# A change to a kernel

A Trainium2 kernel in raw Bass. Each change is traced through the code before it is run; then its result is given, and at the end why.

## The inputs

The reference program's inputs, by name, type and shape:

~~~text
x: float32 [3125, 96]
src: int32 [50000]
dst: int32 [50000]
edge_attr_32: float32 [50000, 32]
L0_gnn_W: float32 [3, 96, 96]
L0_gnn_att_src: float32 [3, 4, 24]
L0_gnn_att_dst: float32 [3, 4, 24]
L0_gnn_bias: float32 [3, 96]
L1_gnn_We: float32 [32, 96]
L1_gnn_be: float32 [96]
L1_gnn_W1: float32 [96, 96]
L1_gnn_b1: float32 [96]
L1_gnn_W2: float32 [96, 96]
L1_gnn_b2: float32 [96]
L1_gnn_gamma: float32 [96]
L1_gnn_beta: float32 [96]
L2_gnn_qW: float32 [96, 96]
L2_gnn_kW: float32 [96, 96]
L2_gnn_vW: float32 [96, 96]
~~~

## The kernel

This version passes the check below. Parts that the changes do not touch are left out, as marked.

~~~python
import concourse.bass as bass
from concourse import mybir
from contextlib import ExitStack
P = 128
N, E, D, EA = 3125, 50000, 96, 32
NB = (N + P - 1) // P
NLAST = N - (NB - 1) * P
EP, EJ = 125, 400
NCH = 416
SLOTS = NCH * P
ROWS = SLOTS + 3 * EJ
NOKEY = 4095
BS, BPB = 102, 5
BIG = 1e30
NTILE = 48
KL = 4
NWL = 21
GL, H, C_H = 3, 4, 24
NP = NB * P
GR = NCH // 4
K_STEPS, ALPHA, BETA = 10, 0.1, 0.9
THETA = BETA ** K_STEPS + ALPHA * sum(BETA ** i for i in range(K_STEPS))
def build(nc, x, src, dst, attr, W, att_src, att_dst, bias, We, be, W1, b1, W2, b2, gamma, beta, qW, kW, vW, out):
    f32, i32, bf16, f16 = mybir.dt.float32, mybir.dt.int32, mybir.dt.bfloat16, mybir.dt.float16
    ALU, ACT, AX = mybir.AluOpType, mybir.ActivationFunctionType, mybir.AxisListType
    ctx = ExitStack()
    with ctx:
        pb = lambda n, s, d: ctx.enter_context(nc.psum_tensor(n, s, d))
        sem = lambda n: ctx.enter_context(nc.semaphore(n))
        at = [(nc.sbuf_base + 31) // 32 * 32]
        def sb(name, shape, dt, region=at):
            size = 1
            for s in shape[1:]:
                size *= s
            size *= {f32: 4, i32: 4, bf16: 2, f16: 2}[dt]
            t = nc.alloc_sbuf_tensor_at(name, shape, dt, offset=region[0])
            region[0] += (size + 31) // 32 * 32
            assert region[0] <= nc.sbuf_usable_end, (name, region[0])
            return t
        rows_dst = nc.dram_tensor("rows_dst", [ROWS, 2 + EA], f32)
        rows_src = nc.dram_tensor("rows_src", [ROWS, 2], f32)
        cnt_d = nc.dram_tensor("cnt_d", [NB, P, N], bf16)
        low_d = nc.dram_tensor("low_d", [NB, P, N], bf16)
        far_d = nc.dram_tensor("far_d", [NB, P, N], bf16)
# ... lines 45 to 89 left out
        S = sb("S", [P, NB * (NCH + 4)], f32, so)
# ... lines 91 to 95 left out
        X = sb("X", [P, NB, D], f32, top)
        Y = sb("Y", [P, NB, D], f32, top)
# ... lines 98 to 113 left out
        Q = (N + 3) // 4
# ... lines 115 to 119 left out
        OHB = [sb(f"OHB{k}", [P, 4, P], bf16, pa) for k in range(4)]
        OH = [sb(f"OH{k}", [P, 4, P], f32, pa) for k in range(4)]
        OHT = [sb(f"OHT{k}", [P, 4, P], f32, pa) for k in range(2)]
        M = [sb(f"M{k}", [P, 4, BS], f32, pa) for k in range(2)]
        Z = [sb(f"Z{k}", [P, 4, D], f32, pa) for k in range(2)]
        z4 = [sb(f"z4{k}", [P, 4, 3, H], f32, pa) for k in range(2)]
        G = [sb(f"G{k}", [P, 4, 2 * D], f32, pa) for k in range(4)]
        AR = [sb(f"AR{k}", [P, 4, 2 + EA], f32, pa) for k in range(4)]
# ... lines 128 to 132 left out
        GT = sb("GT", [P, NB, D + H], f32, pa)
        asrow = sb("asrow", [P, H, N], f32, pa)
        GT2 = sb("GT2", [P, NB, 2 * D], f32, [pb1[0]])
        T = sb("T", [P, NB, D], f32, pb1)
        C = sb("C", [P, NB, NP], bf16, pl3)
        U = [sb(f"U{k}", [P, NB, 3, D], bf16, pl3) for k in range(2)]
# ... lines 139 to 152 left out
        ps = pb("ps", [P, 8, 512], f32)
# ... lines 154 to 164 left out
        S_x, S_w, S_wl, S_np, S_ne, S_tabw, S_ready = (sem(n) for n in ("S_x", "S_w", "S_wl", "S_np", "S_ne", "S_tabw", "S_ready"))
# ... lines 166 to 171 left out
        S_adm, S_flag, S_fl, S_C, S_u, S_y3, S_low, S_lowu, S_out, S_one = (sem(n) for n in (
            "S_adm", "S_flag", "S_fl", "S_C", "S_u", "S_y3", "S_low", "S_lowu", "S_out", "S_one"))
        S_st, S_rtq, S_rtd = sem("S_st"), sem("S_rtq"), sem("S_rtd")
        S_cz, S_ohf = sem("S_cz"), sem("S_ohf")
        tab_d = nc.dram_tensor("tab_d", [NP, D + H], f32)
        x1_d = nc.dram_tensor("x1_d", [NP, D], f32)
        kv_d = nc.dram_tensor("kv_d", [NP, 2 * D], f32)
        S_tick = {e: sem("S_tick_" + e) for e in ("pool", "act", "dve", "pe", "sp")}
        def hold(eng, name, s, value):
            eng.wait_ge(s, value)
            eng.sem_inc(S_tick[name], 1)
        def acc_done(gg):
            return gg + 3
        def msg_done(gg):
            return gg + 5
        def max_done(bb, quarter):
            return bb * (4 * H) + (quarter * H + 5 * H)
        S_pl = sem("S_pl")
        block = ctx.enter_context(nc.Block())
        NF = 8
        FC = NCH // NF
        TW = 20
        NT = EJ // TW
        @block.sync
        def _(sp):
# ... lines 197 to 211 left out
            with sp.Fori(0, NB) as b:
                sp.wait_ge(S_ctab, b * 3 + 4)
                sp.dma_start(cnt_d[bass.ds(b, 1), :, :].rearrange("a p n -> p (a n)"), cnt_b[:]).then_inc(S_cout, 16)
                sp.wait_ge(S_ctab, b * 3 + 6)
                sp.dma_start(far_d[bass.ds(b, 1), :, :].rearrange("a p n -> p (a n)"), far_b[:]).then_inc(S_fout, 16)
                sp.wait_ge(S_lowb, b + 2)
                sp.dma_start(low_d[bass.ds(b, 1), :, :].rearrange("a p n -> p (a n)"), low_b[:]).then_inc(S_lout, 16)
            sp.wait_ge(S_ready, 1)
            sp.dma_start(X[0:NLAST, NB - 1, :], x[(NB - 1) * P:N, :]).then_inc(S_wl, 16)
# ... lines 221 to 234 left out
            with sp.Fori(0, GL) as l:
                sp.wait_ge(S_ne, l * NTILE + 20)
                sp.dma_start(tab_d.rearrange("(b p) w -> p b w", p=P), GT[:]).then_inc(S_tabw, 16)
                with sp.Fori(0, NB) as b:
                    for k in range(4):
                        sp.wait_ge(S_max, max_done(l * NB + b - 1, k))
                        w = min(Q, N - k * Q)
                        sp.dma_start(far[k][:, 0:w], far_d[bass.ds(b, 1), :, k * Q:k * Q + w].rearrange("a p n -> p (a n)")).then_inc(S_far[k], 16)
            sp.wait_ge(S_x, GL + 2)
            sp.dma_start(x1_d.rearrange("(b p) w -> p b w", p=P), X[:]).then_inc(S_tabw, 16)
            with sp.Fori(0, GR // 4) as it:
                for k in range(4):
                    sp.wait_ge(S_tr, GL * GR + it * 4 + (k - 3))
                    sp.dma_start(AR[k][:], view[:, bass.ds(it * 16 + 4 * k, 4), :]).then_inc(S_ar[k], 16)
            sp.wait_ge(S_ne, GL * NTILE + 21 + 7 + 25)
            sp.dma_start(kv_d.rearrange("(b p) w -> p b w", p=P), GT2[:]).then_inc(S_tabw, 16)
            sp.wait_ge(S_cz, 1)
# ... lines 252 to 255 left out
            with sp.If(fl > 0):
                with sp.Fori(0, K_STEPS) as t:
                    with sp.Fori(0, NB - 1) as m:
                        for r in range(5):
                            sp.wait_ge(S_lowu, (t * NB + m) * 5 + r + 1)
                            sp.dma_start(low[:], low_d[5 * r:5 * r + 5, :, bass.ds(m * P, P)].rearrange("b p n -> p b n")).then_inc(S_low, 16)
                    for r in range(5):
                        sp.wait_ge(S_lowu, (t * NB + NB - 1) * 5 + r + 1)
# ... lines 264 to 270 left out
        def _(pool):
# ... lines 272 to 284 left out
            nc.gpsimd.affine_select(out=upper[:], in_=upper[:], compare_op=ALU.is_ge, fill=1.0, base=0,
                                    pattern=[[-1, P]], channel_multiplier=1)
            nc.gpsimd.iota(iota128[:], pattern=[[1, P]], base=0, channel_multiplier=0, allow_small_or_imprecise_dtypes=True)
            nc.gpsimd.iota(iotab[:], pattern=[[1, NB]], base=0, channel_multiplier=0, allow_small_or_imprecise_dtypes=True)
            nc.gpsimd.iota(trash[:], pattern=[[1, EJ]], base=SLOTS - EP * EJ, channel_multiplier=EJ, allow_small_or_imprecise_dtypes=True)
            nc.gpsimd.iota(lead[:], pattern=[[1, GR]], base=3, channel_multiplier=0, allow_small_or_imprecise_dtypes=True)
            nc.gpsimd.iota(iotac[:], pattern=[[1, NCH + 4]], base=0, channel_multiplier=0, allow_small_or_imprecise_dtypes=True).then_inc(S_const, 1)
            for s, (pay, rows) in enumerate(((pay_d, rows_dst), (pay_s, rows_src))):
                pool.wait_ge(S_row, s + 1)
# ... lines 294 to 297 left out
                def scatter16(it, s=s, pay=pay, rows=rows):
                    for h in range(4):
                        if s or not isinstance(it, int):
                            pool.wait_ge(S_scat[h], it * 64 + 1600 * s)
                            pool.sem_inc(S_tick['pool'], 1)
                        w = 2 if s else 2 + EA
                        nc.gpsimd.tensor_copy(stage_row[:, 4 * h:4 * h + 4, 0:w], pay[:, bass.ds(it * 16 + 4 * h, 4), :])
                        nc.gpsimd.tensor_copy(stage[:, 4 * h:4 * h + 4], rowi[s][:, bass.ds(it * 16 + 4 * h, 4)]).then_inc(S_stage, 1)
                        pool.wait_ge(S_stage, it * 4 + (h + 1 + s * 100))
                        pool.sem_inc(S_tick['pool'], 1)
                        for k in range(4):
                            c = 4 * h + k
                            pool.indirect_dma_start(
                                out=rows[:, :], out_offset=bass.IndirectOffsetOnAxis(ap=stage[:, c:c + 1], axis=0),
                                in_=stage_row[:, c, 0:w], in_offset=None).then_inc(S_scat[h], 16)
                scatter16(0)
                with pool.Fori(1, EJ // 16) as it:
                    scatter16(it)
                if s == 0:
# ... lines 317 to 320 left out
                    nc.gpsimd.iota(iotas[:], pattern=[[1, N]], base=-(N // 2), channel_multiplier=0,
                                   allow_small_or_imprecise_dtypes=True).then_inc(S_const, 1)
            for h in range(4):
                pool.wait_ge(S_scat[h], 16 * 200)
# ... lines 325 to 338 left out
            def gather_pass(p, gg0, s, table, width):
                hold(pool, "pool", S_tabw, p)
                with pool.Fori(0, GR // 4) as it:
                    for k in range(4):
                        hold(pool, "pool", S_msg, msg_done(gg0 + it * 4 + k - 4))
                        nc.gpsimd.tensor_copy(eidx[:, k, :], gidx[s][:, bass.ds(it * 16 + 4 * k, 4)]).then_inc(S_ei, 1)
                        hold(pool, "pool", S_ei, gg0 + it * 4 + k + 1)
                        for c in range(4):
                            pool.indirect_dma_start(
                                out=G[k][:, c, 0:width], out_offset=None, in_=table[:, :],
                                in_offset=bass.IndirectOffsetOnAxis(ap=eidx[:, k, c:c + 1], axis=0)).then_inc(S_gat[k], 16)
            with pool.Fori(0, GL) as l:
                gather_pass(l * 16 + 16, l * GR, 0, tab_d, D + H)
            gather_pass(16 * (GL + 1), GL * GR, 0, x1_d, D)
            gather_pass(16 * (GL + 2), (GL + 1) * GR, 1, kv_d, 2 * D)
        @block.scalar
        def _(act):
            for s in range(2):
                for t in range(NT):
                    tt = s * NT + t
                    act.wait_ge(S_rank_mm, tt + 1)
                    if s and t == 0:
                        act.wait_ge(S_row, 1)
                    nc.scalar.activation(cnt[:].rearrange("p (b j) -> p b j", j=EJ)[:, :, t * TW:(t + 1) * TW],
# ... lines 363 to 368 left out
            for sm in (S_cout, S_lout, S_fout):
                act.sem_inc(sm, 16)
            with act.Fori(0, NB) as b:
                hold(act, "act", S_blk, b + 2)
                hold(act, "act", S_ctab, b * 3 + 3)
                act.wait_ge(S_lowb, b + 1)
                for k in range(7):
                    w = min(512, N - 512 * k)
                    nc.scalar.activation(cnt32[:, 512 * k:512 * k + w], ps[:, k, 0:w], ACT.Copy).then_inc(S_evc, 1)
                hold(act, "act", S_evc, b * 7 + 14)
                act.wait_ge(S_cout, b * 16 + 16)
                nc.scalar.activation(cnt_b[:], cnt32[:], ACT.Copy).then_inc(S_ctab, 1)
                nc.scalar.activation(sqj[:], cnt32[:], ACT.Square, accum_out=sq1[:]).then_inc(S_ctab, 1)
                act.wait_ge(S_fout, b * 16 + 16)
                nc.scalar.activation(far_b[:], cnt32[:], ACT.Relu, bias=bigc[:, 0:1], scale=-BIG).then_inc(S_ctab, 1)
                hold(act, "act", S_ctab, b * 3 + 6)
            def evacuate(dst, src, t):
                act.wait_ge(S_np, t + 1)
                nc.scalar.activation(dst, src, ACT.Copy).then_inc(S_ne, 1)
            def evac_turned(t0):
                for t in range(7):
                    w = min(512, NP - 512 * t)
                    evacuate(xT[:, 512 * t:512 * t + w], ps[0:D, t, 0:w], t0 + t)
            def edge_pass(kind, gg0, z0):
                rows = EA if kind == "edge" else P
                def turned(g, k):
                    act.wait_ge(S_tr, gg0 + g + 1)
                    nc.scalar.activation(OHT[k % 2][0:rows, :, :].rearrange("p c w -> p (c w)"), ps[0:rows, 5, :], ACT.Copy).then_inc(S_oht, 1)
                def widened(g, k):
                    act.wait_ge(S_oh, gg0 + g + 1)
                    nc.scalar.activation(OH[k][:], OHB[k][:], ACT.Copy).then_inc(S_ohf, 1)
                def weights(g, k):
                    if kind == "edge":
                        act.wait_ge(S_ex, gg0 + g)
                    else:
                        act.wait_ge(S_z, z0 + (g + 1) * 3)
                        act.wait_ge(S_acc, acc_done(gg0 + g - 2))
                        nc.scalar.activation(M[k % 2][:, :, D:D + H], z4[k % 2][:, :, 2, :], ACT.Exp).then_inc(S_exp, 1)
                def step(it, k, left):
                    g = it * 4 + k
                    if left >= 1:
                        weights(g + 1, k + 1)
                    if left >= 2:
                        turned(g + 2, k + 2)
                    if left >= 3:
                        widened(g + 3, (k + 3) % 4)
                for k in range(3):
                    widened(k, k)
                turned(0, 0)
                weights(0, 0)
                turned(1, 1)
                with act.Fori(0, GR // 4 - 1) as it:
                    for k in range(4):
                        step(it, k, 4)
                for k in range(4):
                    step(GR // 4 - 1, k, 3 - k)
            roots = [0]
            def root(a):
                roots[0] += 1
                act.wait_ge(S_rtq, roots[0])
                nc.scalar.activation(a, a, ACT.Sqrt).then_inc(S_rtd, 1)
            with act.Fori(0, GL) as l:
                t0 = l * NTILE
                hold(act, "act", S_x, l + 1)
                one = bass.ds(l, 1)
                nc.scalar.activation(wcur[:], W_all[:, one, :].rearrange("p a d -> p (a d)"), ACT.Copy)
                nc.scalar.activation(acur[:], A_all[:, one, :].rearrange("p a d -> p (a d)"), ACT.Copy)
# ... lines 436 to 456 left out
            for t in range(7):
                w = min(512, NP - 512 * t)
                act.wait_ge(S_np, t0 + 7 + t + 1)
                nc.scalar.activation(hT[:, 512 * t:512 * t + w], ps[0:D, t, 0:w], ACT.Relu, bias=col[:, 0:1]).then_inc(S_ne, 1)
            for t in range(7):
                w = min(512, NP - 512 * t)
                act.wait_ge(S_np, t0 + 14 + t + 1)
                nc.scalar.activation(xT[:, 512 * t:512 * t + w], ps[0:D, t, 0:w], ACT.Identity, bias=col[:, 1:2]).then_inc(S_ne, 1)
            root(col[:, 5:6])
            root(ld[1][:])
# ... lines 467 to 469 left out
            for b in range(NB):
                act.wait_ge(S_np, t0 + b + 1)
                nc.scalar.activation(GT2[:, b, :], ps[:, b % 7, 0:2 * D], ACT.Copy)
                nc.scalar.activation(adm[:, b // 5, (b % 5) * BS:(b % 5) * BS + D], ps[:, b % 7, 2 * D:3 * D], ACT.Copy).then_inc(S_ne, 1)
            edge_pass("cross", (GL + 1) * GR, (GL * 3 + 1) * GR)
            root(rdeg[:])
            root(ld[1][:])
            root(ld[1][:])
        @block.tensor
        def _(pe):
            pe.wait_ge(S_const, 1)
            for s in range(2):
                pe.wait_ge(S_ohk, s + 1)
                for t in range(NT):
                    tt = s * NT + t
                    if tt >= 2:
                        pe.wait_ge(S_rank_used, tt - 1)
                        pe.wait_ge(S_cnt, tt - 1)
                    oh = ohk[:, t * TW:(t + 1) * TW, :].rearrange("p j b -> p (j b)")
                    nc.tensor.matmul(ps[:, tt % 2, 0:TW * NB], upper[:], oh, start=True, stop=True)
                    nc.tensor.matmul(ps[:, 2 + tt % 2, 0:TW * NB], ones_b[:], oh, start=True, stop=True).then_inc(S_rank_mm, 1)
            pe.wait_ge(S_rank_used, 2 * NT)
            pe.wait_ge(S_cnt, 2 * NT)
            pe.wait_ge(S_const, 2)
            pe.sem_inc(S_cmm, 4)
            with pe.Fori(0, NCH // 4) as it:
                for s in range(4):
                    g = it * 4 + s
                    pe.wait_ge(S_oh2, g + 1)
                    r = pe.value_load(edge[0:1, bass.ds(g, 1)], min_val=0, max_val=1)
                    with pe.If(r > 0):
                        b = pe.value_load(blki[0:1, bass.ds(g, 1)], min_val=0, max_val=NB - 1)
                        pe.wait_ge(S_cmm, g + 4)
                        pe.sem_inc(S_blk, 1)
                        for k in range(7):
                            w = min(512, N - 512 * k)
                            hold(pe, "pe", S_evc, b * 7 + k + 1)
                            mm = nc.tensor.matmul(ps[:, k, 0:w], ohd[s][:], ohs[s][:, 512 * k:512 * k + w], start=True, stop=True, skip_group_check=True)
                        mm.then_inc(S_cmm, 1)
                    pe.end_ifs()
                    with pe.If(r < 1):
                        for k in range(7):
                            w = min(512, N - 512 * k)
                            mm = nc.tensor.matmul(ps[:, k, 0:w], ohd[s][:], ohs[s][:, 512 * k:512 * k + w], start=False, stop=True, skip_group_check=True)
                        mm.then_inc(S_cmm, 1)
                    pe.end_ifs()
            pe.wait_ge(S_cmm, NCH + 4)
            pe.sem_inc(S_blk, 1)
            pe.sem_inc(S_acc, 2)
            pe.sem_inc(S_lowu, 1)
            def transposes(src, t0):
                for t in range(7):
                    for b in range(4 * t, min(4 * t + 4, NB)):
                        mm = nc.tensor.matmul(ps[0:D, t, (b % 4) * P:(b % 4 + 1) * P], src[:, b, :], ident[:], start=True, stop=True)
                    mm.then_inc(S_np, 1)
                pe.wait_ge(S_ne, t0 + 7)
            def through(weight, src, t0):
                for t in range(7):
                    w = min(512, NP - 512 * t)
                    nc.tensor.matmul(ps[0:D, t, 0:w], weight, src[:, 512 * t:512 * t + w], start=True, stop=True).then_inc(S_np, 1)
                pe.wait_ge(S_ne, t0 + 7)
            def edge_pass(kind, gg0):
                s = 1 if kind == "cross" else 0
                width = {"gat": D + H, "edge": D + 1, "cross": D + H + 1}[kind]
                terms = 2 * H if kind == "gat" else D
                def turn(g, k, use):
                    pe.wait_ge(S_oh, gg0 + g + 1)
                    if kind == "edge":
                        pe.wait_ge(S_ar[k], (use + 1) * 16)
                    for c in range(4):
                        if kind == "edge":
                            mm = nc.tensor.matmul(ps[0:EA, 5, c * P:(c + 1) * P], AR[k][:, c, 2:], ident[:], start=True, stop=True)
                        else:
                            mm = nc.tensor.matmul(ps[:, 5, c * P:(c + 1) * P], OHB[k][:, c, :], identb[:], start=True, stop=True)
                    mm.then_inc(S_tr, 1)
                def offsets(g):
                    off = []
                    for c in range(2):
                        v = pe.value_load(offt[s][0:1, bass.ds(g * 2 + c, 1)], min_val=0, max_val=2 ** 22 - 1)
                        off += [(v & 2047) * 2, (v >> 11) * 2]
                    return [nc.s_assert_within(o, 0, 4 * 512 + 4 * BS, skip_runtime_bounds_check_because="offsets of the blocks of a banked array") for o in off]
                def terms_of_keys(g, k):
                    if kind != "edge":
                        off = held[k] = offsets(g)
                    if kind == "gat":
                        pe.wait_ge(S_adm, gg0 + g + 1)
                    pe.wait_ge(S_msg, msg_done(gg0 + g - 3))
                    pe.wait_ge(S_oht, gg0 + g + 1)
                    for c in range(4):
                        o = ps[:, 6 + k % 2, c * P:c * P + terms]
                        if kind == "edge":
                            mm = nc.tensor.matmul(o, OHT[k % 2][0:EA + 1, c, :], We_sb[:], start=True, stop=True)
                        else:
                            mm = nc.tensor.matmul(o, OHT[k % 2][:, c, :], admf[:, bass.ds(off[c], terms)], start=True, stop=True)
                    mm.then_inc(S_ex, 1)
                def sums(g, k):
                    off = held[k] if k and kind != "edge" else offsets(g)
                    pe.wait_ge(S_ohf, gg0 + g + 1)
                    pe.wait_ge(S_msg, msg_done(gg0 + g))
                    for c in range(4):
                        mm = nc.tensor.matmul(psf[:, bass.ds(off[c], width)], OH[k][:, c, :], M[k % 2][:, c, 0:width],
                                              start=False, stop=True, skip_group_check=True)
                    mm.then_inc(S_acc, 1)
                def step(it, k, left):
                    g = it * 4 + k
                    if left >= 1:
                        terms_of_keys(g + 1, (k + 1) % 4)
                    if left >= 2:
                        turn(g + 2, (k + 2) % 4, it + (k >= 2))
                    sums(g, k)
                held = [None] * 4
                for k in range(5):
                    nc.tensor.matmul(ps[:, k, 0:BPB * BS], zer[:, 0:P], zer[:, 0:BPB * BS], start=True, stop=True, skip_group_check=True)
                turn(0, 0, 0)
                terms_of_keys(0, 0)
                turn(1, 1, 0)
                with pe.Fori(0, GR // 4 - 1) as it:
                    for k in range(4):
                        step(it, k, 4)
                for k in range(4):
                    step(GR // 4 - 1, k, 3 - k)
            with pe.Fori(0, GL) as l:
                t0 = l * NTILE
                pe.wait_ge(S_x, l + 1)
                pe.wait_ge(S_w, l + 1)
                transposes(X, t0)
                through(wcur[:], xT, t0 + 7)
                for k in range(5):
                    for b in range(5):
                        bb = 5 * k + b
                        nc.tensor.matmul(ps[:, k, b * BS:b * BS + D], xT[:, bb * P:(bb + 1) * P], wcur[:], start=True, stop=True)
                        mm = nc.tensor.matmul(ps[:, k, b * BS + D:b * BS + D + H], hT[:, bb * P:(bb + 1) * P], acur[:, 0:H], start=True, stop=True)
                    mm.then_inc(S_np, 1)
                for b in range(NB):
                    mm = nc.tensor.matmul(ps[:, 5, b * H:(b + 1) * H], hT[:, b * P:(b + 1) * P], acur[:, H:2 * H], start=True, stop=True)
                mm.then_inc(S_np, 1)
                for h in range(H):
                    for t in range(7):
                        w = min(512, N - 512 * t)
                        pe.wait_ge(S_ne, t0 + (20 if h == 0 else 20 + 7 * (h - 1) + t + 1))
                        nc.tensor.matmul(ps[:, t, 0:w], abc[:, h, :], hT[:, 512 * t:512 * t + w], start=True, stop=True).then_inc(S_np, 1)
                pe.wait_ge(S_ne, t0 + NTILE)
                edge_pass("gat", l * GR)
            pe.wait_ge(S_x, GL + 2)
            edge_pass("edge", GL * GR)
            t0 = GL * NTILE
            pe.wait_ge(S_x, GL + 3)
            pe.wait_ge(S_oht, (GL + 1) * GR)
            transposes(T, t0)
            through(W1_sb[:], xT, t0 + 7)
            through(W2_sb[:], hT, t0 + 14)
            pe.wait_ge(S_one, 1)
            for b in range(NB):
                mm = nc.tensor.matmul(ps[:, b // 5, (b % 5) * D:(b % 5 + 1) * D], hT[:, b * P:(b + 1) * P], ident[0:D, 0:D], start=True, stop=True)
            mm.then_inc(S_one, 1)
            pe.wait_ge(S_x, GL + 4)
            t0 += 21
            transposes(X, t0)
            t0 += 7
            for b in range(NB):
                pe.wait_ge(S_ne, t0 + max(0, b - 6))
                nc.tensor.matmul(ps[:, b % 7, 0:3 * D], xT[:, b * P:(b + 1) * P], Wkvq[:], start=True, stop=True).then_inc(S_np, 1)
            pe.wait_ge(S_ne, t0 + NB)
            edge_pass("cross", (GL + 1) * GR)
            pe.wait_ge(S_x, GL + 5)
            nc.tensor.matmul(ps[0:1, 7, 0:P], big_hit[:, 0:1], ident[:], start=True, stop=True).then_inc(S_flag, 1)
            pe.wait_ge(S_flag, 2)
            fl = pe.value_load(flag[0:1, 0:1], min_val=0, max_val=1)
            pe.wait_ge(S_C, 16 * NB)
            with pe.Fori(0, K_STEPS // 2) as t2:
                for half in range(2):
                    t = t2 * 2 + half
                    with pe.Fori(0, 5) as it:
                        for k5 in range(5):
                            m = it * 5 + k5
                            hold(pe, "pe", S_u, (t + 1) * NB)
                            hold(pe, "pe", S_u, (t + 1) * NB + m - 4)
                            o = ps[:, k5, 0:3 * D]
                            for k in range(NB):
                                mm = nc.tensor.matmul(o, C[:, k, bass.ds(m * P, P)], U[half][:, k, :, :].rearrange("p a d -> p (a d)"),
                                                      start=(k == 0), stop=(k == NB - 1), skip_group_check=True)
                                if k == 0:
                                    with pe.If(fl > 0):
                                        for r in range(5):
                                            hold(pe, "pe", S_low, ((t * NB + m) * 5 + r + 1) * 16)
                                            for q in range(5):
                                                ml = nc.tensor.matmul(o, low[:, q, :], U[half][:, 5 * r + q, :, :].rearrange("p a d -> p (a d)"),
                                                                      start=False, stop=False, skip_group_check=True)
                                            ml.then_inc(S_lowu, 1)
                                    pe.end_ifs()
                            mm.then_inc(S_y3, 1)
        @block.vector
        def _(dve):
            n, base = [0], [0]
            def link(ins):
                n[0] += 1
                ins.then_inc(S_dve, 1)
                dve.wait_ge(S_dve, base[0] + n[0])
            dve.wait_ge(S_key, 32)
            dve.wait_ge(S_const, 1)
            nc.vector.tensor_copy(pay_s[:, :, 0], keys[0][:])
            link(nc.vector.tensor_copy(pay_s[:, :, 1], keys[1][:]))
            dve.wait_ge(S_fill, 16 * (NF + 1))
            nc.vector.tensor_copy(pay_d[:, :, 0], keys[1][:])
            nc.vector.tensor_copy(pay_d[:, :, 1], keys[0][:]).then_inc(S_pay, 2)
            for s in range(2):
                if s:
                    dve.wait_ge(S_row, 1)
                link(nc.vector.tensor_single_scalar(hi_i[:], keys[s][:], 7, ALU.arith_shift_right))
                link(nc.vector.tensor_copy(hi[:], hi_i[:]))
                hb = hi[:].unsqueeze(2).to_broadcast([P, EJ, NB])
                nc.vector.tensor_tensor(ohk[:], hb, iotab[:].unsqueeze(1).to_broadcast([P, EJ, NB]), ALU.is_equal).then_inc(S_ohk, 1)
                for t in range(NT):
                    tt = s * NT + t
                    dve.wait_ge(S_rank_mm, tt + 1)
                    tmp = S[:, 0:TW * NB].rearrange("p (j b) -> p j b", b=NB)
                    link(nc.vector.tensor_tensor(tmp, ps[:, tt % 2, 0:TW * NB].rearrange("p (j b) -> p j b", b=NB),
                                                 ohk[:, t * TW:(t + 1) * TW, :], ALU.mult))
                    nc.vector.tensor_reduce(rank[:, t * TW:(t + 1) * TW], tmp, AX.X, ALU.add).then_inc(S_rank_used, 1)
                    dve.wait_ge(S_rank_used, tt + 1)
                dve.wait_ge(S_cnt, (s + 1) * NT)
                Sf = S[:, 0:NB * EJ]
                link(nc.vector.tensor_tensor_scan(Sf, cnt[:], cnt[:], 0.0, ALU.add, ALU.max))
                send, before, tot, chn, cend, corr, tb, tc_ = (t25[:, k, :] for k in range(8))
                link(nc.vector.tensor_copy(send, Sf.rearrange("p (b j) -> p b j", j=EJ)[:, :, EJ - 1]))
                link(nc.vector.memset(before, 0.0))
                link(nc.vector.tensor_copy(before[:, 1:NB], send[:, 0:NB - 1]))
                link(nc.vector.tensor_tensor(tot, send, before, ALU.subtract))
                link(nc.vector.tensor_copy(t25i[:], tot))
                link(nc.vector.tensor_single_scalar(t25i[:], t25i[:], 7, ALU.arith_shift_right))
                link(nc.vector.tensor_copy(chn, t25i[:]))
                link(nc.vector.tensor_scalar_add(chn, chn, 1.0))
                link(nc.vector.tensor_tensor_scan(cend, chn, chn, 0.0, ALU.add, ALU.max))
                link(nc.vector.tensor_tensor(corr, cend, chn, ALU.subtract))
                link(nc.vector.scalar_tensor_tensor(corr, corr, float(P), before, ALU.mult, ALU.subtract))
                link(nc.vector.tensor_tensor(cnt[:], Sf, cnt[:], ALU.subtract))
# ... lines 706 to 735 left out
                if s == 0:
# ... lines 737 to 744 left out
                    link(nc.vector.tensor_tensor(lastb[:, 0:GR], lastb[:, 0:GR], lead[:], ALU.is_gt))
                    link(nc.vector.tensor_reduce(lastb[:, GR:GR + 1], lastb[:, 0:GR], AX.X, ALU.max))
                    link(nc.vector.tensor_copy(early[:, 0:1], lastb[:, GR:GR + 1]))
                nc.vector.tensor_copy(rowi[s][:], pos[:]).then_inc(S_row, 1)
            dve.wait_ge(S_srt, 16)
            def tables(s, rows):
                nc.vector.tensor_copy(gidx[s][:], rows[:, :, 0])
                link(nc.vector.memset(krel[s][:], float(NOKEY)))
                link(nc.vector.tensor_copy(krel[s][:, 0:NCH], rows[:, :, 1]))
                nc.vector.scalar_tensor_tensor(krel[s][:], blk[s][:], -float(P), krel[s][:], ALU.mult, ALU.add).then_inc(S_tab, 1)
                dve.wait_ge(S_tab, s + 1)
                link(nc.vector.tensor_copy(krelb[s][:], krel[s][:, 0:NCH]))
# ... lines 757 to 762 left out
            def low_part(b):
                dve.wait_ge(S_ctab, b * 3 + 6)
                dve.wait_ge(S_lout, b * 16 + 16)
                nc.vector.tensor_tensor(low_b[:], cnt32[:], cnt_b[:], ALU.subtract)
                dve.wait_ge(S_lowb, b + 1)
                nc.vector.tensor_tensor(csq[:], csq[:], sq1[:], ALU.max).then_inc(S_lowb, 1)
            with dve.Fori(0, NCH // 4) as it:
                for s in range(4):
                    g = it * 4 + s
                    dve.wait_ge(S_cmm, g + 1)
                    nc.vector.tensor_scalar(ohd[s][:], iota128[:], krel[0][:, bass.ds(g, 1)], None, ALU.is_equal)
                    nc.vector.tensor_scalar(ohs[s][:], iotas[:], srcc[:, bass.ds(g, 1)], None, ALU.is_equal).then_inc(S_oh2, 1)
                    r = dve.value_load(lowat[0:1, bass.ds(g + 1, 1)], min_val=0, max_val=1)
                    with dve.If(r > 0):
                        b = dve.value_load(blki[0:1, bass.ds(g, 1)], min_val=1, max_val=NB - 1)
                        low_part(b - 1)
                    dve.end_ifs()
            low_part(NB - 2)
            low_part(NB - 1)
# ... lines 782 to 795 left out
            def one_hots(s, g, k):
                kr = krelb[s][:, bass.ds(g * 4, 4)].unsqueeze(2).to_broadcast([P, 4, P])
                nc.vector.tensor_tensor(OHB[k][:], iota128b[:].unsqueeze(1).to_broadcast([P, 4, P]), kr, ALU.is_equal).then_inc(S_oh, 1)
            def max_quarter(b, bb, k):
                w = min(Q, N - k * Q)
                hold(dve, "dve", S_far[k], (bb + b + 1) * 16)
                hold(dve, "dve", S_max, max_done(bb + b, k - 1))
                for h in range(H):
                    nc.vector.tensor_tensor_reduce(out=junk[h][:, 0:w], in0=asrow[:, h, k * Q:k * Q + w], in1=far[k][:, 0:w], scale=1.0, scalar=-3e38,
                                                   op0=ALU.subtract, op1=ALU.max, accum_out=mx4[:, k, h:h + 1]).then_inc(S_max, 1)
                if k < 3:
                    return
                col0 = nc.s_assert_within(b * BS + ((b * 205) >> 10) * (512 - BPB * BS), 0, 4 * 512 + 4 * BS,
                                          skip_runtime_bounds_check_because="offsets of the blocks of a banked array")
                dve.wait_ge(S_max, max_done(bb + b, 3))
                nc.vector.tensor_reduce(mxt[:, 0, :], mx4[:].rearrange("p k h -> p h k"), AX.X, ALU.max).then_inc(S_mxt, 1)
                dve.wait_ge(S_mxt, (bb + b) * 3 + 1)
                nc.vector.tensor_tensor(mxt[:, 1, :], admf[:, bass.ds(col0, H)], mxt[:, 0, :], ALU.add).then_inc(S_mxt, 1)
                dve.wait_ge(S_mxt, (bb + b) * 3 + 2)
                nc.vector.scalar_tensor_tensor(admf[:, bass.ds(col0 + H, H)], mxt[:, 1, :], 0.2, mxt[:, 1, :], ALU.mult, ALU.max).then_inc(S_mxt, 1)
                hold(dve, "dve", S_mxt, (bb + b) * 3 + 3)
            def block_max(b, bb):
                for k in range(4):
                    max_quarter(b, bb, k)
            def edge_pass(kind, gg0, gat0, z0, e0, bb=None):
                s = 1 if kind == "cross" else 0
                def scores(g, k, use):
                    z, h = z4[k % 2], Z[k % 2]
                    e = ps[:, 6 + k % 2, :].rearrange("p (c w) -> p c w", w=P)
                    hold(dve, "dve", S_gat[k], (gat0 + use + 1) * 64)
                    hold(dve, "dve", S_msg, msg_done(gg0 + g - 2))
                    dve.wait_ge(S_ex, gg0 + g + 1)
                    if kind == "gat":
                        nc.vector.tensor_tensor(z[:, :, 0, :], G[k][:, :, D:D + H], e[:, :, 0:H], ALU.add).then_inc(S_z, 1)
                        dve.wait_ge(S_z, z0 + g * 3 + 1)
                        nc.vector.scalar_tensor_tensor(z[:, :, 1, :], z[:, :, 0, :], 0.2, z[:, :, 0, :], ALU.mult, ALU.max).then_inc(S_z, 1)
                        dve.wait_ge(S_z, z0 + g * 3 + 2)
                        nc.vector.tensor_tensor(z[:, :, 2, :], z[:, :, 1, :], e[:, :, H:2 * H], ALU.subtract).then_inc(S_z, 1)
                    elif kind == "edge":
                        nc.vector.tensor_tensor(h[:], G[k][:, :, 0:D], e[:, :, 0:D], ALU.add).then_inc(S_z, 1)
                    else:
                        nc.vector.tensor_tensor(h[:], G[k][:, :, 0:D], e[:, :, 0:D], ALU.mult).then_inc(S_z, 1)
                        dve.wait_ge(S_z, z0 + g * 3 + 1)
                        nc.vector.tensor_reduce(z[:, :, 0, :], h[:].rearrange("p c (h d) -> p c h d", h=H), AX.X, ALU.add).then_inc(S_z, 1)
                        dve.wait_ge(S_z, z0 + g * 3 + 2)
                        nc.vector.tensor_scalar(z[:, :, 2, :], z[:, :, 0, :], 10.0, -10.0, ALU.min, ALU.max).then_inc(S_z, 1)
                def messages(g, k):
                    m = M[k % 2]
                    if kind == "edge":
                        dve.wait_ge(S_acc, acc_done(gg0 + g - 2))
                        dve.wait_ge(S_z, z0 + g + 1)
                        nc.vector.tensor_scalar(m[:, :, 0:D], Z[k % 2][:], 0.0, None, ALU.max).then_inc(S_msg, 1)
                    else:
                        heads = m[:, :, D:D + H].unsqueeze(3).to_broadcast([P, 4, H, C_H])
                        v = G[k][:, :, 0:D] if kind == "gat" else G[k][:, :, D:2 * D]
                        dve.wait_ge(S_exp, e0 + g + 1)
                        nc.vector.tensor_tensor(m[:, :, 0:D].rearrange("p c (h d) -> p c h d", h=H),
                                                v.rearrange("p c (h d) -> p c h d", h=H), heads, ALU.mult).then_inc(S_msg, 1)
                def step(it, k, left, beside=False):
                    g = it * 4 + k
                    messages(g, k)
# ... lines 857 to 861 left out
                    if kind == "gat":
                        if beside:
                            with dve.If(early_r < 1):
                                max_quarter(it + 2, bb, k)
                            dve.end_ifs()
                        if left >= 2:
                            dve.sem_inc(S_adm, 1)
# ... lines 869 to 871 left out
                if kind == "gat":
                    with dve.Fori(0, 2) as b:
                        block_max(b, bb)
                    early_r = dve.value_load(early[0:1, 0:1], min_val=0, max_val=1)
                    with dve.If(early_r > 0):
                        with dve.Fori(2, NB) as b:
                            block_max(b, bb)
                    dve.end_ifs()
                    dve.sem_inc(S_adm, 2)
                scores(0, 0, 0)
                if kind == "gat":
                    done = NB - 2
                    with dve.Fori(0, done) as it:
                        for k in range(4):
                            step(it, k, 4, True)
                with dve.Fori(done, GR // 4 - 1) as it:
                    for k in range(4):
                        step(it, k, 4)
# ... lines 890 to 894 left out
            def banked(t):
                return t.rearrange("p (k b) w -> p k b w", b=BPB)
            roots = [0]
            def inv_sqrt(a):
                roots[0] += 1
                dve.sem_inc(S_rtq, 1)
                dve.wait_ge(S_rtd, roots[0])
                link(nc.vector.reciprocal(a, a))
            def normalise():
                link(nc.vector.tensor_reduce(ld[0][:], T[:], AX.X, ALU.add))
                link(nc.vector.tensor_scalar(ld[0][:], ld[0][:], 1.0 / D, None, ALU.mult))
                link(nc.vector.tensor_tensor(T[:], T[:], ld[0][:].unsqueeze(2).to_broadcast([P, NB, D]), ALU.subtract))
                link(nc.vector.tensor_tensor(X[:], T[:], T[:], ALU.mult))
                link(nc.vector.tensor_reduce(ld[1][:], X[:], AX.X, ALU.add))
                link(nc.vector.tensor_scalar(ld[1][:], ld[1][:], 1.0 / D, 1e-5, ALU.mult, ALU.add))
                inv_sqrt(ld[1][:])
                nc.vector.tensor_tensor(X[:], T[:], ld[1][:].unsqueeze(2).to_broadcast([P, NB, D]), ALU.mult).then_inc(S_x, 1)
            n0 = n[0]
            with dve.Fori(0, GL) as l:
# ... lines 914 to 924 left out
                link(nc.vector.tensor_tensor(X[:], X[:], bcur[:].unsqueeze(1).to_broadcast([P, NB, D]), ALU.add))
                nc.vector.tensor_scalar(X[:], X[:], 0.0, None, ALU.max).then_inc(S_x, 1)
                dve.wait_ge(S_x, l + 2)
                assert n[0] == KL, n[0]
# ... lines 929 to 939 left out
            nc.vector.tensor_tensor(banked(T[:]), banked(X[:]), acc[:, :, :, 0:D], ALU.add).then_inc(S_x, 1)
            dve.wait_ge(S_ne, GL * NTILE + 21)
            hn = xT[:, 0:N]
            link(nc.vector.tensor_reduce(col[:, 4:5], hn, AX.X, ALU.add))
# ... lines 944 to 950 left out
            link(nc.vector.tensor_scalar(hn, hn, col[:, 5:6], col[:, 3:4], ALU.mult, ALU.add))
            nc.vector.tensor_scalar(hT[:, 0:N], hn, 0.0, None, ALU.max).then_inc(S_one, 1)
            dve.wait_ge(S_one, 2)
            link(nc.vector.tensor_tensor(banked(T[:]), banked(X[:]), ps[:, 0:5, 0:BPB * D].rearrange("p k (b w) -> p k b w", w=D), ALU.add))
# ... lines 955 to 982 left out
            link(nc.vector.tensor_tensor(U[0][:, :, 2, :], Y[:], U[0][:, :, 1, :], ALU.subtract))
            nc.vector.tensor_scalar(Y[:], X[:], ALPHA, None, ALU.mult).then_inc(S_u, NB)
            dve.wait_ge(S_u, NB)
            with dve.Fori(0, K_STEPS // 2) as t2:
                for half in range(2):
                    t = t2 * 2 + half
                    un = U[1 - half]
                    with dve.Fori(0, 5) as it:
                        for k in range(5):
# ... lines 992 to 994 left out
                            w = [w3[:, q, :].unsqueeze(1) for q in range(4)]
                            dve.wait_ge(S_y3, t * NB + b + 1)
                            nc.vector.tensor_reduce(w3[:, 0, :], ps[:, k, 0:3 * D].rearrange("p (a d) -> p d a", d=D), AX.X, ALU.add).then_inc(S_st, 1)
                            dve.wait_ge(S_st, c6 + 1)
# ... lines 999 to 1007 left out
                            dve.wait_ge(S_st, c6 + 6)
                            nc.vector.tensor_tensor(un[:, row, 2, :], w[2], un[:, row, 1, :], ALU.subtract).then_inc(S_u, 1)
            dve.wait_ge(S_u, NB * (K_STEPS + 1))
            link(nc.vector.tensor_scalar(T[:], Y[:], 1.0 / ALPHA, None, ALU.mult))
            link(nc.vector.scalar_tensor_tensor(T[:], X[:], 1.0 / THETA, T[:], ALU.mult, ALU.add))
# ... lines 1013 to 1015 left out
_INS = ["x", "src", "dst", "edge_attr_32", "L0_gnn_W", "L0_gnn_att_src", "L0_gnn_att_dst", "L0_gnn_bias", "L1_gnn_We", "L1_gnn_be",
        "L1_gnn_W1", "L1_gnn_b1", "L1_gnn_W2", "L1_gnn_b2", "L1_gnn_gamma", "L1_gnn_beta", "L2_gnn_qW", "L2_gnn_kW", "L2_gnn_vW"]
def kernel(**inputs):
# ... lines 1019 to 1024 left out
    for name in _INS:
        a = _np.ascontiguousarray(inputs[name])
        arrays[f"in_{name}_dram"] = a
        args.append(nc.dram_tensor(f"in_{name}_dram", a.shape, _mybir.dt.from_np(a.dtype), kind="ExternalInput").ap())
    args.append(nc.dram_tensor("out_0_dram", (N, D), _mybir.dt.float32, kind="ExternalOutput").ap())
# ... lines 1030 to 1033 left out
~~~

## The check

Each version is built for the chip and then run in the instruction-level simulator with its race detector on. The run must end, and the outputs must be finite and agree with the reference within bounds. A version can fail by a data race, a semaphore race, a deadlock, NaN or inf, wrong values, a read of memory that it has not written, or a refusal by the build. The simulator fills memory that was never written with NaN and refuses most reads of bytes that still belong to an earlier tile.

## Change 1, to the kernel above

~~~diff
--- before.py
+++ after.py
@@ -522,12 +522,11 @@
                     for b in range(4 * t, min(4 * t + 4, NB)):
                         mm = nc.tensor.matmul(ps[0:D, t, (b % 4) * P:(b % 4 + 1) * P], src[:, b, :], ident[:], start=True, stop=True)
                     mm.then_inc(S_np, 1)
-                pe.wait_ge(S_ne, t0 + 7)
             def through(weight, src, t0):
                 for t in range(7):
                     w = min(512, NP - 512 * t)
+                    pe.wait_ge(S_ne, t0 - 7 + t + 1)
                     nc.tensor.matmul(ps[0:D, t, 0:w], weight, src[:, 512 * t:512 * t + w], start=True, stop=True).then_inc(S_np, 1)
-                pe.wait_ge(S_ne, t0 + 7)
             def edge_pass(kind, gg0):
                 s = 1 if kind == "cross" else 0
                 width = {"gat": D + H, "edge": D + 1, "cross": D + H + 1}[kind]
@@ -595,6 +594,7 @@
                 transposes(X, t0)
                 through(wcur[:], xT, t0 + 7)
                 for k in range(5):
+                    pe.wait_ge(S_ne, t0 + 7 + (5 * k + 4) // 4 + 1)
                     for b in range(5):
                         bb = 5 * k + b
                         nc.tensor.matmul(ps[:, k, b * BS:b * BS + D], xT[:, bb * P:(bb + 1) * P], wcur[:], start=True, stop=True)
@@ -606,7 +606,10 @@
                 for h in range(H):
                     for t in range(7):
                         w = min(512, N - 512 * t)
-                        pe.wait_ge(S_ne, t0 + (20 if h == 0 else 20 + 7 * (h - 1) + t + 1))
+                        if h:
+                            pe.wait_ge(S_ne, t0 + 20 + 7 * (h - 1) + t + 1)
+                        else:
+                            pe.wait_ge(S_ne, t0 + (14 + t + 1 if t < 5 else 20))
                         nc.tensor.matmul(ps[:, t, 0:w], abc[:, h, :], hT[:, 512 * t:512 * t + w], start=True, stop=True).then_inc(S_np, 1)
                 pe.wait_ge(S_ne, t0 + NTILE)
                 edge_pass("gat", l * GR)
@@ -618,6 +621,7 @@
             transposes(T, t0)
             through(W1_sb[:], xT, t0 + 7)
             through(W2_sb[:], hT, t0 + 14)
+            pe.wait_ge(S_ne, t0 + 21)
             pe.wait_ge(S_one, 1)
             for b in range(NB):
                 mm = nc.tensor.matmul(ps[:, b // 5, (b % 5) * D:(b % 5 + 1) * D], hT[:, b * P:(b + 1) * P], ident[0:D, 0:D], start=True, stop=True)
@@ -627,7 +631,7 @@
             transposes(X, t0)
             t0 += 7
             for b in range(NB):
-                pe.wait_ge(S_ne, t0 + max(0, b - 6))
+                pe.wait_ge(S_ne, t0 - 7 + b // 4 + 1 if b < 7 else t0 + b - 6)
                 nc.tensor.matmul(ps[:, b % 7, 0:3 * D], xT[:, b * P:(b + 1) * P], Wkvq[:], start=True, stop=True).then_inc(S_np, 1)
             pe.wait_ge(S_ne, t0 + NB)
             edge_pass("cross", (GL + 1) * GR)
@@ -636,28 +640,33 @@
             pe.wait_ge(S_flag, 2)
             fl = pe.value_load(flag[0:1, 0:1], min_val=0, max_val=1)
             pe.wait_ge(S_C, 16 * NB)
-            with pe.Fori(0, K_STEPS // 2) as t2:
-                for half in range(2):
-                    t = t2 * 2 + half
-                    with pe.Fori(0, 5) as it:
-                        for k5 in range(5):
-                            m = it * 5 + k5
-                            hold(pe, "pe", S_u, (t + 1) * NB)
-                            hold(pe, "pe", S_u, (t + 1) * NB + m - 4)
-                            o = ps[:, k5, 0:3 * D]
-                            for k in range(NB):
-                                mm = nc.tensor.matmul(o, C[:, k, bass.ds(m * P, P)], U[half][:, k, :, :].rearrange("p a d -> p (a d)"),
-                                                      start=(k == 0), stop=(k == NB - 1), skip_group_check=True)
-                                if k == 0:
-                                    with pe.If(fl > 0):
+            def propagate(with_low):
+                with pe.Fori(0, K_STEPS // 2) as t2:
+                    for half in range(2):
+                        t = t2 * 2 + half
+                        hold(pe, "pe", S_u, (t + 1) * NB)
+                        with pe.Fori(0, 5) as it:
+                            for k5 in range(5):
+                                m = it * 5 + k5
+                                hold(pe, "pe", S_u, (t + 1) * NB + m - 4)
+                                o = ps[:, k5, 0:3 * D]
+                                for k in range(NB):
+                                    mm = nc.tensor.matmul(o, C[:, k, bass.ds(m * P, P)], U[half][:, k, :, :].rearrange("p a d -> p (a d)"),
+                                                          start=(k == 0), stop=(k == NB - 1), skip_group_check=True)
+                                    if k == 0 and with_low:
                                         for r in range(5):
                                             hold(pe, "pe", S_low, ((t * NB + m) * 5 + r + 1) * 16)
                                             for q in range(5):
                                                 ml = nc.tensor.matmul(o, low[:, q, :], U[half][:, 5 * r + q, :, :].rearrange("p a d -> p (a d)"),
                                                                       start=False, stop=False, skip_group_check=True)
                                             ml.then_inc(S_lowu, 1)
-                                    pe.end_ifs()
-                            mm.then_inc(S_y3, 1)
+                                mm.then_inc(S_y3, 1)
+            with pe.If(fl < 1):
+                propagate(False)
+            pe.end_ifs()
+            with pe.If(fl > 0):
+                propagate(True)
+            pe.end_ifs()
         @block.vector
         def _(dve):
             n, base = [0], [0]
~~~

### Trace

1. Hunks in order.
- `transposes`: drops the closing `S_ne >= t0 + 7`.
- `through`: drops its closing wait and adds `S_ne >= t0 - 7 + t + 1` before each tile. It touches banks 0 to 6, xT and hT.
- GAT block loop (banks 0 to 4, xT, hT): a new wait before each k.
- GAT head loop: the h = 0 wait becomes per bank.
- Edge section: an explicit `S_ne >= t0 + 21` after the W2 product.
- Kvq loop (banks b % 7, xT): a new wait for b < 7.
- Propagation: one If around the whole nest, on each side of `fl`, and the `(t + 1) * NB` hold moves outside the m loop.

2. GAT `through(wcur[:], xT, t0 + 7)`. With l = 0 the argument is 7, so tile t waits for S_ne >= t + 1. `evac_turned(t0)` copies `ps[0:D, t, ...]` to `xT[:, 512 * t:...]`, and each copy increments S_ne. Tile 0 waits for 1, tile 3 for 4, tile 6 for 7. At each, both the xT columns that are read and the bank that is overwritten have been released by copy t. Is tile 1 of xT possibly unread while PE overwrites bank 1? No: the wait for 2 comes after copy 1. ScalarE is a strict FIFO and the increments sit on the copies themselves. Closed by `pe.wait_ge(S_ne, t0 - 7 + t + 1)`.

3. GAT block loop. The wait is `t0 + 7 + (5 * k + 4) // 4 + 1`. The values for t0 = 0:
- k = 0: 9, hT tiles 0 and 1. Blocks 0 to 4 reach column 640, which is tile 1.
- k = 1: 10, blocks 5 to 9, tile 2.
- k = 2: 11, blocks to 14, tile 3.
- k = 3: 12, blocks to 19, tile 4.
- k = 4: 14, block 24, tile 6.

The bank written is k, and copy 7 + k has emptied it in each case (8 to 12 needed, 9, 10, 11, 12, 14 waited). Bank 5 is written next, after 14, so its tile is gone too. The ScalarE lines that fill hT in this section are left out. The count 7 + 7 + 5 + 1 + 28 = 48 = NTILE agrees with the PE increments.

4. GAT head loop, h = 0. Tile t < 5 waits for t0 + 15 + t, the copy of bank t if the hidden copies run in the order of the increments. Tile 5 waits for 20, which covers bank 5. Tile 6 waits for 20, and bank 6 was last used by `through`, released at 14. Could abc be written late? Its writer is not printed, so no finding rests on it. For h = 1 the value is 20 + t + 1, unchanged. The close `S_ne >= t0 + NTILE` still precedes the edge pass.

5. Edge section, base 144. W1 tile t waits for 144 + t + 1. W2 tile t waits for 151 + t + 1, which is the Relu copy into hT of the same tile and bank. The W2 copies write xT, which W1 read. Each of those copies waits for `S_np >= t0 + 14 + t + 1`, after all W1 products, since matmuls complete in program order. The later writes to banks 0 to 4 come after `pe.wait_ge(S_ne, t0 + 21)`. Nothing is lost here.

6. Second transposition: t0 becomes 165 and `transposes(X, t0)` fills banks 0 to 6, tile t in bank t (`ps[0:D, t, ...]`), with S_np reaching 172. Bank reuse before it: DVE read banks 0 to 4 for the T sum before the later S_x increments, and PE waits for `S_x >= GL + 4`. Ordered.

7. Kvq loop, t0 = 172. The new wait for b < 7 is `t0 - 7 + b // 4 + 1`.
- b = 0: 166. Copy 0 is done, and it reads xT tile 0 and writes bank 0. Fine.
- b = 1: `1 // 4` is 0, so again 166. It reads xT columns 128 to 255, which are in tile 0, fine. It writes `ps[:, 1, 0:3 * D]`, that is bank 1, columns 0 to 287, all partitions.

What releases bank 1? It holds the transposed blocks 4 to 7, and ScalarE's copy of tile 1 into `xT[:, 512:1024]` raises S_ne to 167. PE waits only for 166. The reader of bank 1 and this writer are thus unordered.

8. Does another wait cover it? The removed `pe.wait_ge(S_ne, t0 + 7)` at the end of `transposes` required 172 before the loop. Between it and b = 1 only the b = 0 wait at 166 remains. ScalarE starts copy 1 upon `S_np >= 167`, already true once bank 1 is filled, so copy 1 begins right when copy 0 ends, which is the same event that frees PE. PE then writes banks 0, 1, 2 and 3 on 166 alone. Needed are 167 for bank 1, 168 for bank 2, 169 for bank 3. b = 4 waits for 167 and needs 170. b = 6 waits for 167 and needs 172.

9. Could the call that copies these tiles be something other than tile t from bank t? The ScalarE line at this place is left out, but `transposes` puts the tiles in banks 0 to 6, and any reader of bank 1 counted at S_ne 167 or later is unordered with this write. If the copies were in another order, b = 0 or another b would break instead. For seven banks one completed copy frees only one, while PE overwrites four.

10. Consequence. By the Trainium skill's PSUM page, a TensorE write beside a ScalarE read on one bank and quadrant is a collision even at disjoint columns, and nothing arbitrates it. Here the columns coincide too (0 to 287 of the tile's 512), so transposed X could also be overwritten before it is read, giving wrong k, v, q. The race detector sees the unordered pair whichever way the timing falls. Nothing waits on a value that cannot arrive, so no hang comes before it.

11. For b >= 7 the value is t0 + b - 6: b = 7 waits for 173, the copy of Kvq result 0 in bank 0. As before.

12. Propagation. The removed If nests inside the k loop, and its replacements test fl < 1 and fl > 0 on a 0-or-1 value, so one branch runs. The S_low, S_lowu and S_y3 counts per m are the same. The `S_u >= (t + 1) * NB` hold once per t suffices, since S_u only grows. U[half] is complete from it. The first m holds NB * (t + 1) - 4, already met. No fault seen.

13. Ranking: the only fault found is the Kvq loop at b = 1 to 6. It lies in straight-line code that every run reaches, with no other ordering path in the printed code. The GAT, W1 and W2 changes close by their per-tile waits. The forecast is a data race on PSUM bank 1 between TensorE's write and ScalarE's read.

Verdict before the run: it fails with a data race (chance of passing: 4 in 100).

### Result

The version failed with a data race.

~~~text
PsumBankConflict: PSUM bank conflict (core 0): PE WRITE(ps) and the earlier Activation READ(ps) both use PSUM bank 1, partitions 0-31, and nothing orders them: the earlier instruction is Activation instruction #1617 and engine PE is only synchronized with Activation instructions through #1616.
Prior Instruction I-1934 : ACT Activation wait:S[S_np]>=167 out=[dt.float32@xT_124_set+512:[[3200, 96], [1, 512]]] in=[dt.float32@ps_set+512:[[4096, 96], [1, 512]], 0, 1, 0] func=ActivationFunctionType.Copy  update:S[S_ne]++1
Current Instruction I-4492 :  PE Matmult wait:S[S_ne]>=166 out=[dt.float32@ps_set+512:[[4096, 128], [1, 288]]] in=[dt.float32@Wkvq_118_set:[[288, 96], [1, 288]], dt.float32@xT_124_set+128:[[3200, 96], [1, 128]]] start_tensor_calc=True stop_tensor_calc=True tile_size=(128, 128) tile_position=(0, 0)  update:S[S_np]++1
~~~

## Trying a fix

Step 7 found it: I-4492 is Kvq b = 1, writing bank 1 on S_ne 166; I-1934, ScalarE's copy out of bank 1, waits for S_np 167 and raises S_ne to 167. The repair must wait for copy b, t0 - 7 + b + 1, for b = 0 to 6.

~~~diff
--- before.py
+++ after.py
@@ -632,5 +632,5 @@
             t0 += 7
             for b in range(NB):
-                pe.wait_ge(S_ne, t0 - 7 + b // 4 + 1 if b < 7 else t0 + b - 6)
+                pe.wait_ge(S_ne, t0 + b - 6)
                 nc.tensor.matmul(ps[:, b % 7, 0:3 * D], xT[:, b * P:(b + 1) * P], Wkvq[:], start=True, stop=True).then_inc(S_np, 1)
             pe.wait_ge(S_ne, t0 + NB)
~~~

With t0 = 172 the waits are 166 to 172 for b = 0 to 6, which release bank b and also xT tile b // 4; b >= 7 keeps its values. The copies need only S_np up to 172, already issued, so no deadlock arises. The GAT and W1/W2 waits come earlier in PE order than the reported pair. The remaining risk is the reshaped propagation, which runs later, though its counts and bank waits match the old ones. Chance of passing: 88 in 100.

The patched version passed the check.

The run confirms that one wait, `pe.wait_ge(S_ne, t0 + b - 6)`, clears the race and that no second fault shows in the simulator; the patched version was not run on a chip. The patch cures the fault without excess order: product b waits for exactly the copy that frees its bank. It gives up only the unsafe early start of b = 1 to 6. The other hunks passed together, and none was tested alone.

## Why change 1 failed

The rule is that a TensorE write needs an order after another engine's read of the same PSUM bank and quadrant. It comes from the message and from the Trainium skill's PSUM page; on a chip an overlap in time is a collision, and since the columns coincide, a write that lands before the copy reads them destroys the transposed X as well; the version was not run there. Before the change, `pe.wait_ge(S_ne, t0 + 7)` in `transposes` and the loop's own `t0 + max(0, b - 6)` both asked for 172 at b = 0 to 6.

The trace in hindsight. The forecast was right, and by the real cause. Steps 7 and 8 decided it, and their counts hold on recount, including those for b = 4 and b = 6.

Step 9 left open whether the hidden copies take tile t from bank t; the message settles it for tile 1, and for the other tiles only the passing run in the simulator supports it. Steps 2 to 5 also rested on left-out ScalarE lines, among them the calls of `evac_turned`. The patched version keeps those changed waits, which supports them in the simulator only. Of the two propagation branches a run takes only the one that `fl` selects, so a pass says nothing of a branch that was not taken.

To carry over. When one closing wait is split into per-tile waits, compute two counts for each matmul, one for the tile it reads and one for the PSUM bank it overwrites, and check that this wait, or an earlier one on the same engine, reaches the larger. Where the two are counted on different semaphores, check each by itself.
